# A change to a kernel

A Trainium2 kernel in raw Bass. Each change is traced through the code before it is run; then its result is given, and at the end why.

## The inputs

The reference program's inputs, by name, type and shape:

~~~text
x: float32 [4, 512, 512]
ctx_1024: float32 [4, 512, 256]
mask_BxS2_bf1: bool [4, 512]
L0_attn_Wq_w: float32 [512, 512]
L0_attn_Wq_b: float32 [512]
L0_attn_Wk_w: float32 [32, 512]
L0_attn_Wk_b: float32 [32]
L0_attn_Wv_w: float32 [32, 512]
L0_attn_Wv_b: float32 [32]
L0_xattn_Wq: float32 [128, 256]
L0_xattn_bq: float32 [128]
L0_xattn_Wk: float32 [128, 256]
L0_xattn_bk: float32 [128]
L0_ffn_gate_up_packed: int32 [2816, 64]
L0_ffn_gate_up_scales: float16 [4, 2816]
L0_ffn_down_packed: int32 [512, 176]
L0_ffn_down_scales: float16 [11, 512]
L1_attn_Wqkv_w: float32 [1536, 512]
L1_attn_Wqkv_b: float32 [1536]
L1_attn_out_w: float32 [512, 512]
L1_attn_out_b: float32 [512]
L1_xattn_Wq: float32 [512, 2048]
L1_xattn_Wk: float32 [256, 1024]
L1_xattn_Wv: float32 [256, 1024]
L1_xattn_Wo: float32 [2048, 512]
L1_ffn_Wr: float32 [32, 512]
L1_ffn_U: float32 [32, 512, 16]
L1_ffn_V: float32 [32, 16, 512]
L1_ffn_attr: float32 [32, 32]
L1_ffn_Wa: float32 [1, 32]
~~~

## The kernel

This version passes the check below. Parts that the changes do not touch are left out, as marked.

~~~python
from contextlib import ExitStack
import concourse.bass as bass
from concourse import mybir
P = 128
F32 = mybir.dt.float32
F32R = mybir.dt.float32r
BF16 = mybir.dt.bfloat16
F16 = mybir.dt.float16
I32 = mybir.dt.int32
U32 = mybir.dt.uint32
U8 = mybir.dt.uint8
ALU = mybir.AluOpType
ACT = mybir.ActivationFunctionType
AX = mybir.AxisListType
B, S, D = 4, 512, 512
QT = S // P
T = B * QT
KC = D // P
TOK = B * S
NH, HD = 16, 32
C = 256
CC = C // P
class State:
# ... lines 24 to 37 left out
    def sems(self, *names):
        return [self.sem(n) for n in names]
def tensors(nc, stack):
    def sb(name, shape, dt):
        return stack.enter_context(nc.sbuf_tensor(name, shape, dt))
    def ps(name, shape, dt=F32):
        return stack.enter_context(nc.psum_tensor(name, shape, dt))
# ... lines 45 to 49 left out
    st.x_in = x_in
def layer0_attention(st, *args):
    st.l0_args = args
class Preparation:
    def __init__(self, st, loads, jobs, fills):
        self.st, self.loads, self.jobs, self.fills, self.banks = st, loads, jobs, fills, []
        self.loaded, self.filled, self.turned, self.hi_done, self.lo_done = st.sems(
            "w_loaded", "w_filled", "w_turned", "w_hi", "w_lo")
# ... lines 58 to 65 left out
    def turn(self, pe, j):
        sources, hi, lo = self.jobs[j]
        bank = self.banks[j % len(self.banks)]
# ... lines 69 to 72 left out
        at = 0
        for s in sources:
            rows, cols = s.shape
# ... lines 76 to 120 left out
def norm_to_features(st, name, loads=(), jobs=(), fills=()):
    nc = st.nc
    R = 4
    var_ready, std_ready, chain, xn_ready, turned, hi_done, bank_free = st.sems(
        "var_ready", "std_ready", "norm_chain", "xn_ready", "x_turned", "xT_hi_done", "x_bank_free")
    prep = Preparation(st, loads, jobs, fills)
    with ExitStack() as stack:
        sb, ps = tensors(nc, stack)
# ... lines 129 to 131 left out
        bank = [ps(f"{name}_bank{s}", [P, KC, P]) for s in range(R)]
        prep.banks = [ps(f"{name}_w_bank{s}", [P, 512]) for s in range(R)] if jobs else []
        with nc.Block() as block:
# ... lines 135 to 163 left out
            def _(act):
# ... lines 165 to 168 left out
                for t in range(T):
                    act.wait_ge(turned, t + 1)
                    act.activation(st.xT_hi[:, :, t * P:(t + 1) * P], bank[t % R][:], ACT.Copy).then_inc(hi_done, 1)
            @block.tensor
            def _(pe):
                for j in range(len(jobs)):
                    prep.turn(pe, j)
                for t in range(T):
# ... lines 177 to 181 left out
                    last.then_inc(turned, 1)
def project(st, name, wT_hi, wT_lo, bias, kinds, q_dram, k_dram, v, vh):
# ... lines 184 to 189 left out
    rows = vh * HD
    V_LAG = min(NV, 2)
    projected, hi_done, lo_done, vT_ready, v_turned, v_read = st.sems(
        "projected", "hi_done", "lo_done", "vT_ready", "v_turned", "v_read")
    stored = st.sems("stored_0", "stored_1")
    with ExitStack() as stack:
        sb, ps = tensors(nc, stack)
# ... lines 197 to 199 left out
        bank = [ps(f"{name}_bank{s}", [P, S]) for s in range(2)]
        v_bank = ps(f"{name}_v_bank", [P, QT, P])
        with nc.Block() as block:
            @block.tensor
            def _(pe):
                pe.sem_inc(v_turned, 2)
                with pe.Fori(0, B) as b:
                    def turn_v(n):
                        pe.wait_ge(vT_ready, b * NV + n + 3)
                        pe.wait_ge(v_read, b * NV + n + 1)
# ... lines 210 to 245 left out
            def _(dve):
                dve.sem_inc(lo_done, NQK)
                dve.sem_inc(v_read, 1)
                with dve.Fori(0, B) as b:
                    for f in range(NT):
                        if f >= NQK:
# ... lines 252 to 256 left out
                            last.then_inc(v_read, 1)
# ... lines 258 to 276 left out
class PairAttention:
    R = 6
    def __init__(self, st, stack, name, q_dram, k_dram, v, per_head, out, written_out=0):
        self.written_out = written_out
        self.st, self.q_dram, self.k_dram, self.v, self.per_head, self.out = st, q_dram, k_dram, v, per_head, out
# ... lines 282 to 284 left out
        self.maxed, self.max_read, self.ms_ready, self.mrow_turned, self.mrow_ready, self.scored, self.exp_done = \
            st.sems("maxed", "max_read", "ms_ready", "mrow_turned", "mrow_ready", "scored", "exp_done")
        self.weighed, self.oT_ready, self.turned, self.o_read, self.max_hi_done, self.rden_done, self.on_done = \
            st.sems("weighed", "oT_ready", "turned", "o_read", "max_hi_done", "rden_done", "on_done")
        self.ks_made, self.vs_cleared, self.vs_made, self.v_staged, self.ms_cleared = \
            st.sems("ks_made", "vs_cleared", "vs_made", "v_staged", "ms_cleared")
        self.loaded = st.sems(*(f"qk_loaded_{s}" for s in range(self.R)))
        sb, ps = tensors(st.nc, stack)
# ... lines 293 to 299 left out
        self.on = sb(f"{name}_on", [P, QT, 2, HD], F32)
        self.vs = [sb(f"{name}_vs{s}", [P, QT, 2, self.W], F32) for s in range(2)]
        self.oT = sb(f"{name}_oT", [P, S], F32)
# ... lines 303 to 307 left out
    def rounds(self, eng, body):
        R, NP = self.R, self.NP
# ... lines 310 to 321 left out
    def load(self, sp, p, s):
        b, h = p // (NH // 2), p % (NH // 2)
        cols, rows = bass.ds(b * S, S), bass.ds(h * self.W, self.W)
# ... lines 325 to 327 left out
        for dst, part, src in ((self.qs[s], 0, q_src[0]), (self.ks[s], 2, k_src[0])):
            sp.dma_start(dst[part * HD:part * HD + HD].bitcast(F32), src).then_inc(self.loaded[s], 16)
        for n in range(2):
            sp.dma_start(self.qs[s][(n + 1) * HD:(n + 2) * HD].bitcast(F32), q_src[n]).then_inc(self.loaded[s], 16)
            sp.dma_start(self.ks[s][n * HD:(n + 1) * HD].bitcast(F32), k_src[n]).then_inc(self.loaded[s], 16)
# ... lines 333 to 344 left out
    def maximum(self, pe, p, s, j):
        n, q = j // QT, j % QT
        if j == 0:
            pe.wait_ge(self.loaded[s], 96 // self.R * (p - s) + 96)
# ... lines 349 to 376 left out
    def turn(self, pe, p):
# ... lines 378 to 383 left out
        last.then_inc(self.turned, 1)
    def tensor(self, pe, beside=None):
        R = self.R
# ... lines 387 to 421 left out
    def stage_values(self, pool):
        def stage(p, s):
            b, h = p // (NH // 2), p % (NH // 2) * 2
            reached(pool, self.weighed, p - 1)
            for n in range(2):
                values = self.v[:, bass.ds(b * QT, QT), bass.ds(h + n, 1) if self.per_head else slice(0, 1), :]
# ... lines 428 to 434 left out
    def rows(self, act, p, s):
# ... lines 436 to 439 left out
    def take_oT(self, act, p):
        act.wait_ge(self.weighed, p + 1)
        reached(act, self.turned, p)
        act.activation(self.oT[:], self.o_bank[:], ACT.Copy).then_inc(self.oT_ready, 1)
# ... lines 444 to 478 left out
    def invert(self, dve, p):
        dve.wait_ge(self.turned, p + 1)
        dve.reciprocal(self.rden[:], self.o4[:, :, :, HD:HD + 1]).then_inc(self.rden_done, 1)
    def normalise(self, dve, p):
# ... lines 483 to 485 left out
        dve.tensor_tensor(self.on[:] if self.add else self.dest(p), self.o4[:, :, :, 0:HD],
                          self.rden[:].to_broadcast([P, QT, 2, HD]), ALU.mult).then_inc(self.o_read, 1)
    def add_out(self, dve, p):
        if self.add:
            dve.wait_ge(self.o_read, p + 1)
            dve.tensor_tensor(self.dest(p), self.dest(p), self.on[:], ALU.add).then_inc(self.on_done, 1)
# ... lines 492 to 514 left out
def attend(st, name, q_dram, k_dram, v, per_head, out):
    nc = st.nc
    with ExitStack() as stack:
        att = PairAttention(st, stack, name, q_dram, k_dram, v, per_head, out)
        with nc.Block() as block:
# ... lines 520 to 524 left out
            def _(pe):
# ... lines 526 to 528 left out
                pe.wait_ge(att.ks_made, 1)
# ... lines 530 to 548 left out
    sb, _ = tensors(st.nc, st.ctx)
    st.x = sb("x_res", [P, T, D], F32)
    st.ident = sb("ident", [P, P], F32)
    st.ident_r = sb("ident_r", [P, P], F32R)
def features(st, stack, name):
    st.xT_hi = sb_tensor(st.nc, stack, f"{name}_xT_hi", [P, KC, TOK], F32R)
    st.xT_lo = sb_tensor(st.nc, stack, f"{name}_xT_lo", [P, KC, TOK], F32R)
def column(v):
    return v.rearrange("(p a) -> p a", a=1)
class Ring:
    def __init__(self, st, name, banks, jobs):
        self.st, self.banks, self.jobs = st, banks, jobs
        self.turned, self.hi_done, self.lo_done = st.sems(f"{name}_turned", f"{name}_hi_done", f"{name}_lo_done")
    def turn(self, pe, j):
        sources, hi, lo = self.jobs[j]
        bank = self.banks[j % len(self.banks)]
        reached(pe, self.lo_done, j - len(self.banks) + 1)
        at = 0
        for s in sources:
            rows, cols = s.shape
            last = pe.transpose(bank[0:cols, at:at + rows], s, self.st.ident[0:rows, 0:rows])
            at += rows
        last.then_inc(self.turned, 1)
# ... lines 572 to 575 left out
    def take_hi(self, act, j):
        act.wait_ge(self.turned, j + 1)
# ... lines 578 to 582 left out
    def take_both(self, dve, j):
        dve.wait_ge(self.turned, j + 1)
        dve.tensor_copy(self.jobs[j][1], self.view(j)).then_inc(self.hi_done, 1)
        self.take_lo(dve, j)
class Norm:
    def __init__(self, st, stack, name, xn):
        sb, _ = tensors(st.nc, stack)
        self.st, self.name = st, name
# ... lines 591 to 594 left out
    def begin(self, xn):
        self.xn, self.links, self.groups = xn, 0, {}
        self.chain, self.var_ready, self.std_ready, self.xn_ready = self.st.sems(
# ... lines 598 to 602 left out
    def stats(self, dve, g, tiles):
        for t in range(tiles.start, tiles.stop):
            self.tile_stats(dve, t)
        self.combine(dve, g, tiles)
# ... lines 607 to 620 left out
    def root(self, act, g, tiles):
        act.wait_ge(self.var_ready, g + 1)
        act.activation(self.mv[:, 2, tiles], self.mv[:, 1, tiles], ACT.Sqrt).then_inc(self.std_ready, 1)
    def scales(self, dve, g, known=None):
# ... lines 625 to 631 left out
                          ALU.mult, ALU.add).then_inc(self.xn_ready, 1)
class PackedWeights:
    MAG, SIGN, BASE = 7 << 22, 1 << 31, 124 << 23
    def __init__(self, st, stack, I):
        sb, _ = tensors(st.nc, stack)
# ... lines 637 to 672 stand in the diff
            shift = at - 4 * j
            op = ALU.logical_shift_left if shift >= 0 else ALU.logical_shift_right
            gu_words = self.packed[:].rearrange("p (n c) w -> p c n w", n=2)[:, bass.ds(c, 1), :, :]\
                .rearrange("p a n w -> p (a n) w")
            dn_words = self.dpacked[:, :, bass.ds(c * (P // 8), P // 8)]
# ... lines 678 to 684 left out
    def column_scales(self, dve, c):
        return dve.tensor_copy(self.csc[:, :, 0:2 * KC].rearrange("p r (n k) -> p r n k", n=2),
                               self.scale[:, :, bass.ds(c, 1), 0:2, :].rearrange("p r a n k -> p r (a n) k"))
    def values(self, dve):
        g = self.mag[:].bitcast(F32)
        return dve.scalar_tensor_tensor(self.w32[:], g, 0.25, g, ALU.min, ALU.add)
# ... lines 691 to 693 left out
    def scale_weights(self, act, pieces=range(9)):
        w32, csc = self.w32, self.csc
        for i in pieces:
            part = w32[:, 2, :] if i == 8 else w32[:, i // KC, i % KC * P:(i % KC + 1) * P]
            last = act.activation(part, part, ACT.Identity, bias=csc[:, 1, i:i + 1], scale=csc[:, 0, i:i + 1])
        return last
def batch_tiles(b):
    return slice(b * QT, (b + 1) * QT)
def project_and_attend(st, Wq_w, Wq_b, Wk_w, Wk_b, Wv_w, Wv_b):
    nc, x_in = st.nc, st.x_in
    NF = KC + 1
    q_dram = nc.dram_tensor("l0_q", (2, D, TOK), F32).ap()
    k_dram = nc.dram_tensor("l0_k", (2, HD, TOK), F32).ap()
    NW = D + 2 * HD
    st.carried = ExitStack()
# ... lines 709 to 712 left out
        st.ffn_x = [sb_tensor(nc, under, f"ffn_xA_{part}", [P, 2, KC, S], F32R) for part in ("hi", "lo")]
    later = sb_tensor(nc, st.carried, "fa_raw", [P, 2 * KC * NW])
    with ExitStack() as under:
# ... lines 716 to 718 left out
        k_hi, k_lo = (sb_tensor(nc, under, f"l0_k_{part}", [HD, S], F32R) for part in ("hi", "lo"))
        q_hi, q_lo = ([sb_tensor(nc, under, f"l0_q_{part}{f}", [P, S], F32R) for f in range(KC)]
                      for part in ("hi", "lo"))
    room = 4 * (2 * KC * TOK + 4 * S + 2 * KC * S)
    fa_ctxT = [sb_tensor(nc, st.carried, f"fa_ctxT_{part}", [P, CC, TOK], F32R) for part in ("hi", "lo")]
    fa_wT = [sb_tensor(nc, st.carried, f"fa_wT_{part}", [P, CC, 2 * P], F32R) for part in ("hi", "lo")]
    st.fa_norm = Norm(st, st.carried, "fan", None)
    gate_up_packed, gate_up_scales, down_packed, down_scales = st.ffn_args
    pk = st.packed = PackedWeights(st, st.carried, gate_up_packed.shape[0] // 2)
    st.mix_bytes = 4 * (2 * CC * 2 * P + 13 * T)
    room -= 4 * 2 * CC * TOK + st.mix_bytes + pk.bytes
    st.fa_features = fa_ctxT, fa_wT
    st.fa_raw = (later[:, 0:T * C].rearrange("p (t c) -> p t c", t=T),
                 later[:, T * C:T * C + 2 * C].rearrange("p (n c) -> p n c", n=2))
    ctx_in, fa_Wq, fa_Wk = st.fa_inputs
    with ExitStack() as stack:
        sb, _ = tensors(nc, stack)
# ... lines 736 to 745 stand in the diff
                   st.xT_hi[:, :, t * P:(t + 1) * P], st.xT_lo[:, :, t * P:(t + 1) * P]) for t in range(T)]
        jobs = [([wkv[:, c * P:(c + 1) * P] for c in range(KC)], wT_hi[:, :, D:], wT_lo[:, :, D:])]
        for c in range(KC):
            jobs += [w_jobs[c], x_jobs[c]]
        jobs += x_jobs[KC:]
        ring = Ring(st, "l0r", att.max_bank, jobs)
# ... lines 752 to 758 left out
        fa_ring = Ring(st, "fac", att.max_bank, fa_jobs)
# ... lines 760 to 762 left out
        def last_job(b):
            return job_of(b * QT + QT - 1)
        x_loaded = st.sems(*(f"x_loaded_{b}" for b in range(B)))
        w_loaded, zeroed, made, ident_r_made = st.sems("w_loaded", "ident_zeroed", "ident_made", "ident_r_made")
# ... lines 767 to 774 stand in the diff
        with nc.Block() as block:
            @block.sync
            def _(sp):
                def load_x(b):
                    sp.dma_start(st.x[:, batch_tiles(b), :], x_in[b].rearrange("(q p) d -> p q d", p=P))\
                        .then_inc(x_loaded[b], 16)
                load_x(0)
                sp.dma_start(wkv[0:HD, :], Wk_w).then_inc(w_loaded, 16)
                sp.dma_start(wkv[HD:2 * HD, :], Wv_w).then_inc(w_loaded, 16)
                sp.dma_start(wq, Wq_w.rearrange("(f p) d -> p f d", p=P)).then_inc(w_loaded, 16)
                sp.dma_start(bias[:, 0:KC], Wq_b.rearrange("(f p) -> p f", p=P), allow_slow_non_contiguous=True)\
                    .then_inc(w_loaded, 16)
                for n, w in enumerate((Wk_b, Wv_b)):
                    sp.dma_start(bias[n * HD:(n + 1) * HD, KC:NF], column(w), allow_slow_non_contiguous=True)\
# ... lines 789 to 794 stand in the diff
                    for part, tile in enumerate((k_hi, k_lo)):
                        sp.dma_start(k_dram[part, :, cols], tile[:].bitcast(F32)).then_inc(k_stored, 16)
                    for f in range(KC):
                        sp.wait_ge(lo_done, b * KC + f + 1)
                        for part, tile in enumerate((q_hi, q_lo)):
                            sp.dma_start(q_dram[part, f * P:(f + 1) * P, cols], tile[f][:].bitcast(F32))\
                                .then_inc(q_stored[f], 16)
                    if b == 1:
# ... lines 803 to 805 left out
                        att.first_loads(sp)
# ... lines 807 to 810 left out
                pk.load(sp, gate_up_packed, down_packed, pk_loaded)
# ... lines 812 to 816 left out
                sp.wait_ge(pk_loaded, 32)
            @block.gpsimd
            def _(pool):
                pool.memset(st.ident[:], 0.0).then_inc(zeroed, 1)
                pool.wait_ge(zeroed, 1)
                pool.affine_select(out=st.ident[:], in_=st.ident[:], compare_op=ALU.not_equal, fill=1.0, base=0,
                                   pattern=[[-1, P]], channel_multiplier=1).then_inc(made, 1)
                pool.wait_ge(made, 1)
                att.make_constants(pool)
                pool.wait_ge(v_read, B)
                att.stage_values(pool)
            @block.tensor
            def _(pe):
                def turn_x(t):
                    pe.wait_ge(norm.xn_ready, t + 1)
                    ring.turn(pe, job_of(t))
                def project(b, f):
# ... lines 834 to 842 left out
                    cols = slice(D, D + 2 * HD) if f == 0 else slice((f - 1) * P, f * P)
                    m = 0
                    for c in range(KC):
                        for w, x in ((wT_hi, st.xT_hi), (wT_hi, st.xT_lo), (wT_lo, st.xT_hi)):
                            last = pe.matmul(bank[n % 3][0:cols.stop - cols.start, :], w[:, c, cols],
                                             x[:, c, b * S:(b + 1) * S], start=(m == 0), stop=(m == 3 * KC - 1))
                            m += 1
                    last.then_inc(projected, 1)
# ... lines 851 to 856 stand in the diff
                    last.then_inc(v_turned, 1)
                def maxima(p, tiles):
                    for j in tiles:
                        att.maximum(pe, p, p, j)
                pe.wait_ge(made, 1)
                pe.wait_ge(w_loaded, 16 * 6)
                ring.turn(pe, 0)
                for c in range(KC):
                    ring.turn(pe, 2 * c + 1)
                    turn_x(c)
                for b in range(B - 1):
# ... lines 868 to 870 left out
                    turn_x((b + 1) * QT)
                    project(b, 2)
                    turn_x((b + 1) * QT + 1)
# ... lines 874 to 886 left out
                pe.wait_ge(att.ks_made, 1)
                pe.wait_ge(ident_r_made, 1)
                pe.wait_ge(v_read, B)
# ... lines 890 to 894 left out
                def turn_context(n):
                    if n % 8 >= len(fa_jobs) // 2:
                        return
                    if n == 0:
                        pe.wait_ge(fa_loaded, 48)
                        pe.wait_ge(att.max_read, 8 * att.NP)
# ... lines 901 to 903 left out
            def _(act):
                def take(b, f):
# ... lines 906 to 914 left out
                    act.activation(kv32[:], src[0:2 * HD, :], ACT.Identity, bias=bias[0:2 * HD, KC:NF])
                    reached(act, k_stored, 32 * b)
                    act.activation(k_hi[:], src[0:HD, :], ACT.Identity, bias=bias[0:HD, KC:NF]).then_inc(kv_ready, 1)
                norm.root(act, 0, batch_tiles(0))
                for j in range(last_job(0) + 1):
                    ring.take_hi(act, j)
                for b in range(B - 1):
                    take(b, 0)
                    norm.root(act, b + 1, batch_tiles(b + 1))
                    for f in range(1, NF):
                        take(b, f)
                        for t in AFTER[f]:
                            ring.take_hi(act, job_of((b + 1) * QT + t))
                act.activation(att.warm[:], st.ident[:, 0:1], ACT.Exp)
                for f in range(NF - 1):
# ... lines 930 to 936 stand in the diff
                        if p == first:
                            act.wait_ge(pk_csc, 1)
                            act.wait_ge(pk_f, 1)
                            act.wait_ge(pk_consts, 2)
                        last = pk.scale_weights(act, range(3 * (p - first), 3 * (p - first) + 3))
                        if p == first + 2:
                            last.then_inc(pk_scaled, 1)
                    if p == att.NP - 1:
                        st.fa_norm.root(act, 0, batch_tiles(0))
                att.scalar(act, scale_first_weights)
            @block.vector
            def _(dve):
                def k_low(b):
                    dve.wait_ge(kv_ready, b + 1)
                    dve.tensor_tensor(k_lo[:], kv32[0:HD, :], k_hi[:].bitcast(F32), ALU.subtract)\
                        .then_inc(klo_done, 1)
                def q_low(b, f):
                    dve.wait_ge(hi_done, b * KC + f + 1)
                    dve.scalar_tensor_tensor(q_lo[f][:], bank[(b * NF + f + 1) % 3][:], bias[:, f:f + 1],
# ... lines 956 to 961 stand in the diff
                def prepare(b):
                    dve.wait_ge(x_loaded[b], 16)
                    norm.stats(dve, b, batch_tiles(b))
                def normalise(b):
                    norm.scales(dve, b)
                    for t in range(b * QT, (b + 1) * QT):
                        if b:
                            dve.wait_ge(ring.turned, job_of(t - QT) + 1)
                        norm.normalise(dve, t)
                def reduces(p, tiles):
                    for j in tiles:
                        att.reduce(dve, p, p, j)
                dve.wait_ge(made, 1)
                dve.tensor_copy(st.ident_r[:], st.ident[:]).then_inc(ident_r_made, 1)
# ... lines 976 to 1007 left out
                def unpack_first(p):
                    last = att.NP
                    if p == 2:
                        for row, value in enumerate((4.0, -1.0)):
                            dve.memset(pk.csc[:, row, 2 * KC:], value).then_inc(pk_consts, 1)
                    elif p == 3:
                        dve.wait_ge(pk_loaded, 32)
                        pk.unpack(dve, 0, 0, range(4))
                    elif p == 4:
                        pk.unpack(dve, 0, 0, range(4, 8)).then_inc(pk_mag_in, 1)
                    elif p == 5:
                        pk.unpack(dve, 0, 1, range(4))
                    elif p == last - 14:
                        pk.unpack(dve, 0, 1, range(4, 8)).then_inc(pk_sgn, 1)
# ... lines 1022 to 1029 stand in the diff
                        dve.wait_ge(pk_mag, 1)
                        pk.values(dve).then_inc(pk_f, 1)
                    elif p == last - 11:
                        dve.wait_ge(pk_f, 1)
                        pk.unpack(dve, 1, 0, range(4))
                    elif p == last - 10:
                        pk.unpack(dve, 1, 0, range(4, 8)).then_inc(pk_mag_in, 1)
                    elif p == last - 9:
                        dve.wait_ge(pk_mag_in, 2)
                        pk.exponents(dve)
                    elif p == last - 7:
                        dve.wait_ge(pk_scaled, 1)
                        dve.wait_ge(pk_sgn, 1)
                        pk.put_signs(dve).then_inc(pk_ready, 1)
                    elif p == last - 6:
                        dve.wait_ge(pk_ready, 1)
# ... lines 1046 to 1054 left out
def load_context(st, ctx_in, ctxT_hi, ctxT_lo, more_loads, more_jobs, name):
    with ExitStack() as stack:
        sb, _ = tensors(st.nc, stack)
        raw = sb(f"{name}_ctx", [P, T, C], F32)
# ... lines 1059 to 1064 left out
    st.fa_inputs = ctx_in, Wq, Wk
    st.fa_biases = bq, bk
def mix_by_context(st, bq, bk):
    nc = st.nc
    assert S == D
    with ExitStack() as stack:
        sb, ps = tensors(nc, stack)
# ... lines 1072 to 1076 left out
        norm = st.fa_norm
# ... lines 1078 to 1089 left out
        b_loaded, worked, work_read, hi_done, scored, nmax_ready, exp_done, rden_done, prob_ready = st.sems(
            "b_loaded", "worked", "work_read", "hi_done", "scored", "nmax_ready", "exp_done", "rden_done", "prob_ready")
        pk = st.packed
        pk.norm.begin([t[:] for t in pk.xn])
        mag_in, mag_ready, sgn_ready, f_ready, csc_ready, scaled = st.sems(
            "mag_in", "mag_ready", "sgn_ready", "f_ready", "csc_ready", "scaled")
        jobs, at = [], {}
# ... lines 1097 to 1117 left out
        with nc.Block() as block:
            @block.sync
            def _(sp):
                for n, vec in enumerate((bq, bk)):
                    sp.dma_start(bias[:, n:n + 1], column(vec), allow_slow_non_contiguous=True).then_inc(b_loaded, 16)
                sp.wait_ge(b_loaded, 32)
            @block.tensor
            def _(pe):
# ... lines 1126 to 1143 left out
                def turn_x(b, q):
                    pe.wait_ge(norm.xn_ready, b * QT + q + 1)
                    ring.turn(pe, at["x", b, q])
                def turn_next(q):
                    pe.wait_ge(pk.norm.xn_ready, q + 1)
# ... lines 1149 to 1152 left out
                def mix(b, t):
                    if t == 0:
                        pe.wait_ge(ring.lo_done, at["a", b, QT - 1] + 1)
# ... lines 1156 to 1175 left out
                for b in range(B):
                    more = b + 1 < B
# ... lines 1178 to 1184 left out
                    if more:
                        energies(b + 1, 0)
                    turn_attention(b, 3)
                    if more:
# ... lines 1189 to 1191 left out
                    if more:
                        energies(b + 1, 3)
                    else:
                        turn_next(0)
                        turn_next(1)
                    mix(b, 1)
                    if not more:
# ... lines 1199 to 1211 stand in the diff
                    if b == 0:
                        act.wait_ge(b_loaded, 32)
                    act.wait_ge(worked, qk_use(b, n) + 1)
                    act.activation(hi[n][:], work[n][:], ACT.Identity, bias=bias[:, n:n + 1]).then_inc(hi_done, 1)
                def exponential(b, q):
# ... lines 1217 to 1219 left out
                def normalise(b):
                    act.wait_ge(rden_done, b + 1)
                    for q in range(QT):
                        act.activation(prob[b % 2][:, q, :], prob[b % 2][:, q, :], ACT.Identity,
                                       scale=rden[:, q:q + 1]).then_inc(prob_ready, 1)
                take_qk(0, 0)
                ring.take_hi(act, at["x", 0, 0])
                take_qk(0, 1)
                ring.take_hi(act, at["x", 0, 1])
# ... lines 1229 to 1236 left out
                for b in range(B):
                    more = b + 1 < B
                    if more:
                        take_qk(b + 1, 0)
                    ring.take_hi(act, at["a", b, 0])
                    if more:
                        take_qk(b + 1, 1)
                    for k in range(1, QT):
                        ring.take_hi(act, at["a", b, k])
                    if b == 1:
                        act.wait_ge(csc_ready, 1)
                        act.wait_ge(f_ready, 1)
                        pk.scale_weights(act, range(4))
                    elif b == 2:
                        pk.scale_weights(act, range(4, 9)).then_inc(scaled, 1)
                    if more:
# ... lines 1253 to 1263 stand in the diff
            def _(dve):
                def take_qk(b, n):
                    dve.wait_ge(hi_done, 2 * b + n + 1)
                    dve.scalar_tensor_tensor(lo[n][:], work[n][:], bias[:, n:n + 1], hi[n][:].bitcast(F32),
                                             ALU.add, ALU.subtract).then_inc(work_read, 1)
# ... lines 1269 to 1277 left out
                def normalise(b):
                    norm.scales(dve, b - 1, batch_tiles(0) if b == 0 else None)
                    for q in range(QT):
                        if b:
                            dve.wait_ge(ring.turned, at["x", b - 1, q] + 1)
# ... lines 1283 to 1287 left out
                def take_down():
                    j = at["w", 2]
                    dve.wait_ge(ring.turned, j + 1)
                    dve.tensor_copy(pk.dn[:], ring.view(j)).then_inc(ring.lo_done, 1)
                    dve.sem_inc(ring.hi_done, 1)
                def normalise_next(b):
                    pk.norm.scales(dve, b)
                    for q in range(QT):
                        if b:
                            dve.wait_ge(ring.turned, at["f", q] + 1)
# ... lines 1298 to 1312 left out
                for b in range(B):
                    more = b + 1 < B
                    if more:
                        take_qk(b + 1, 0)
                    ring.take_lo(dve, at["a", b, 0])
                    if more:
                        take_qk(b + 1, 1)
                    for k in range(1, QT):
                        ring.take_lo(dve, at["a", b, k])
                        if b == 1:
                            if k == 1:
                                dve.wait_ge(f_ready, 1)
                            pk.unpack(dve, 2, 0, (2 * k - 2, 2 * k - 1))
                    if more:
                        for q in range(3):
                            maximum(b + 1, q)
                        add(b, 0)
                        maximum(b + 1, 3)
# ... lines 1331 to 1341 stand in the diff
                            ring.take_lo(dve, at["x", b + 1, q])
# ... lines 1343 to 1353 stand in the diff
                        ring.take_lo(dve, at["f", 0])
                        ring.take_lo(dve, at["f", 1])
                        add(b, 1)
                        ring.take_lo(dve, at["f", 2])
                        ring.take_lo(dve, at["f", 3])
                        normalise_next(1)
                        add(b, 2)
                        for t in range(2 * QT, 3 * QT):
                            pk.norm.tile_stats(dve, t)
# ... lines 1363 to 1365 left out
    st.ffn_args = args
# ... lines 1367 to 1369 left out
def four_bit_ffn(st):
    nc, pk = st.nc, st.packed
    NC, w32 = pk.NC, pk.w32
    with ExitStack() as stack:
        sb, ps = tensors(nc, stack)
# ... lines 1375 to 1397 left out
        mag_in, mag_ready, sgn_ready, csc_ready, f_ready, scaled, w_ready, turned, w_hi, turn_read = st.sems(
            "mag_in", "mag_ready", "sgn_ready", "csc_ready", "f_ready", "scaled", "w_ready", "turned",
            "w_hi", "turn_read")
        ysc_ready, y_turned, y_kept = st.sems("ysc_ready", "y_turned", "y_kept")
# ... lines 1402 to 1405 left out
        norm = pk.norm
        norm.begin([t[:] for t in pk.xn])
        gu_done, silu_done, h_ready, h_hi_done, h_lo_done, y_done, y_read, y_zero, sq_done, ms_ready, rms_ready = \
            st.sems("gu_done", "silu_done", "h_ready", "h_hi_done", "h_lo_done", "y_done", "y_read", "y_zero",
# ... lines 1410 to 1418 left out
        with nc.Block() as block:
# ... lines 1420 to 1423 left out
            def _(pe):
                def turn_weights(c, n):
# ... lines 1426 to 1435 left out
                    last.then_inc(turned, 1)
                def gate_up(c, s, b, n, m0, m1):
                    bank = (g_bank, u_bank)[n][b % 2]
# ... lines 1439 to 1448 left out
                def down(c, s, b, t):
# ... lines 1450 to 1460 left out
                def turn_y(t):
                    b = t // QT
                    if t % QT == 0:
                        pe.wait_ge(y_read, KC * (B * (NC - 1) + b + 1) + 2)
                        if t == 0:
                            pe.wait_ge(w_hi, 3 * NC)
# ... lines 1467 to 1472 left out
                def chunk(c, s):
                    known = isinstance(c, int)
                    more = not (known and c == NC - 1)
                    pe.wait_ge(turn_read, 2 * c + 4)
                    for b in range(B):
# ... lines 1478 to 1482 left out
                        def finished(t):
                            if b >= 2 and not more:
                                turn_y(QT * (b - 2) + t)
                            elif known and c == 0 and b < B - 1:
                                if b:
                                    pe.wait_ge(norm.xn_ready, QT * (b - 1) + t + 1)
# ... lines 1489 to 1505 left out
                pe.sem_inc(turned, 3)
# ... lines 1507 to 1520 left out
            def _(act):
# ... lines 1522 to 1524 left out
                def scale_weights(c):
                    act.wait_ge(csc_ready, c + 1)
                    act.wait_ge(f_ready, c + 1)
                    pk.scale_weights(act).then_inc(scaled, 1)
                def take_hi(c, s, n):
                    act.wait_ge(turned, 3 * c + n + 1)
# ... lines 1531 to 1541 left out
                def chunk(c, s):
                    more = not (isinstance(c, int) and c == NC - 1)
# ... lines 1544 to 1593 left out
            def _(dve):
# ... lines 1595 to 1598 left out
                for sem in (mag_ready, csc_ready, f_ready, sgn_ready, w_ready):
                    dve.sem_inc(sem, 2)
                dve.sem_inc(mag_in, 3)
                def magnitudes(c):
                    dve.wait_ge(f_ready, c)
# ... lines 1604 to 1607 left out
                def values(c):
                    dve.wait_ge(scaled, c)
                    pk.column_scales(dve, c).then_inc(csc_ready, 1)
                    dve.wait_ge(mag_ready, c + 1)
                    dve.wait_ge(turned, 3 * c)
                    pk.values(dve).then_inc(f_ready, 1)
# ... lines 1614 to 1649 left out
                def chunk(c, s):
                    known = isinstance(c, int)
                    more = not (known and c == NC - 1)
# ... lines 1653 to 1697 left out
                def normalise(b):
                    for q in range(QT):
                        if b > 1:
                            dve.wait_ge(ring.turned, QT * (b - 2) + q + 1)
# ... lines 1702 to 1733 left out
        last = eng_pe.transpose(bank[:, c * P:(c + 1) * P], source[:, c * P:(c + 1) * P], ident)
    return last
def layer1_attention(st, Wqkv_w, Wqkv_b, out_w, out_b):
    nc = st.nc
    kinds = ["q"] * KC + ["k"] * KC + ["v"] * KC
    q_dram = nc.dram_tensor("l1_q", (2, D, TOK), F32).ap()
    k_dram = nc.dram_tensor("l1_k", (2, D, TOK), F32).ap()
    with ExitStack() as outer:
        sb, _ = tensors(nc, outer)
# ... lines 1743 to 1746 left out
        with ExitStack() as stack:
# ... lines 1748 to 1752 left out
            raw = v[:].rearrange("p t h d -> p (t h d)").rearrange("p (f d) -> p f d", d=D)
# ... lines 1754 to 1766 left out
def sb_tensor(nc, stack, name, shape, dt=F32):
    return stack.enter_context(nc.sbuf_tensor(name, shape, dt))
def output_projection(st, ao, w_hi, w_lo, bias):
    nc = st.nc
    with ExitStack() as stack:
        sb, ps = tensors(nc, stack)
# ... lines 1773 to 1776 left out
        bank = [ps(f"op_bank{s}", [P, D]) for s in range(2)]
        copied, turned, hi_done, lo_done, done, read, biased = st.sems(
            "op_copied", "op_turned", "op_hi", "op_lo", "op_done", "op_read", "op_biased")
        with nc.Block() as block:
# ... lines 1781 to 1786 left out
            def _(pe):
                def turn_a(t, s):
                    pe.wait_ge(copied, t + 1)
                    pe.wait_ge(lo_done, t + 1)
                    turn_tile(pe, turn[s], a32[s], st.ident[:]).then_inc(turned, 1)
# ... lines 1792 to 1810 left out
            def _(act):
                act.sem_inc(done, 2)
                with act.Fori(0, T // 2) as j:
                    for s in range(2):
                        t = 2 * j + s
                        act.wait_ge(turned, t + 1)
# ... lines 1817 to 1819 left out
            def _(dve):
# ... lines 1821 to 1830 left out
                def add(t, s):
# ... lines 1832 to 1834 left out
                    dve.tensor_tensor(xt, bank[s][:], xt, ALU.add).then_inc(read, 1)
# ... lines 1836 to 1847 left out
def routed_mixture(st, Wr, U, V, attr, Wa, out):
    nc = st.nc
    NS, R = Wr.shape[0], U.shape[2]
# ... lines 1851 to 1854 left out
        sb, ps = tensors(nc, stack)
# ... lines 1856 to 2118 left out
def cross_attention(st, ctx_in, mask, Wq, Wk, Wv, Wo):
    nc = st.nc
    HX = 128
# ... lines 2122 to 2125 left out
    scale = HX ** -0.5
    with ExitStack() as stack:
        sb, ps = tensors(nc, stack)
# ... lines 2129 to 2134 left out
        PIECE = KC // 2 * NR * HX
        assert PIECE == 2 * CC * HX == D
        raw = [sb(f"xa_raw{n}", [P, PIECE], F32) for n in range(2)]
# ... lines 2138 to 2185 left out
        with nc.Block() as block:
            @block.sync
            def _(sp):
                def load(g):
                    for i, n in enumerate(STAGING):
# ... lines 2191 to 2197 left out
                        elif i < 3:
                            rows = slice((i - 1) * D // 2, i * D // 2)
# ... lines 2200 to 2211 left out
            def _(pool):
# ... lines 2213 to 2215 left out
                def split_weights(g):
                    loaded = ((64 * g + 32, 0), (32 * g + 16, 1), (64 * g + 48, 0), (32 * g + 32, 1), (64 * g + 64, 0))
# ... lines 2218 to 2549 left out
        st = State(nc, ctx)
# ... lines 2551 to 2575 left out
~~~

## The check

Each version is built for the chip and then run in the instruction-level simulator with its race detector on. The run must end, and the outputs must be finite and agree with the reference within bounds. A version can fail by a data race, a semaphore race, a deadlock, NaN or inf, wrong values, a read of memory that it has not written, or a refusal by the build. The simulator fills memory that was never written with NaN and refuses most reads of bytes that still belong to an earlier tile.

## Change 1, to the kernel above

~~~diff
--- before.py
+++ after.py
@@ -637,36 +637,43 @@
         self.NC = NC = I // P
         self.packed = sb("ffn_packed", [P, 2 * NC, D // 8], I32)
         self.dpacked = sb("ffn_dpacked", [P, KC, I // 8], I32)
-        raw = sb("ffn_raw_scales", [P, 160], F16)
-        self.gu_raw = raw[:, 0:2 * NC * KC].rearrange("p (k f) -> p k f", k=KC)
-        self.dn_raw = raw[:, 2 * NC * KC:3 * NC * KC].rearrange("p (c o) -> p c o", o=KC)
         self.scale = sb("ffn_scale", [P, 2, NC, 3, KC], F32)
         self.csc = sb("ffn_csc", [P, 2, 3 * KC], F32)
         self.mag = sb("ffn_mag", [P, 3, D], I32)
         self.sgn = sb("ffn_sgn", [P, 3, D], I32)
         self.w32 = sb("ffn_w32", [P, 3, D], F32)
+        self.scale_rows = 2 * NC * KC, NC * KC
         self.gu_hi = sb("ffn_gu_hi0", [P, 2, KC, P], F32R)
         self.gu_lo = sb("ffn_gu_lo0", [P, 2, KC, P], F32R)
         self.dn = sb("ffn_dn0", [P, D], F32R)
         self.xn = [sb(f"ffn_xn{q}", [P, D], F32) for q in range(QT)]
         self.norm = Norm(st, stack, "ffn", None)
-        self.bytes = 4 * (2 * NC * D // 8 + KC * I // 8 + 80 + 6 * NC * KC + 6 * KC + 9 * D + 4 * KC * P + D + QT * D
+        self.bytes = 4 * (2 * NC * D // 8 + KC * I // 8 + 6 * NC * KC + 6 * KC + 9 * D + 4 * KC * P + D + QT * D
                           + 13 * T)
     def load(self, sp, gate_up, down, loaded):
         sp.dma_start(self.packed[:], gate_up.rearrange("(f p) w -> p f w", p=P)).then_inc(loaded, 16)
         sp.dma_start(self.dpacked[:], down.rearrange("(o p) w -> p o w", p=P)).then_inc(loaded, 16)
-    def load_scales(self, act, gate_up, down, loaded):
-        for k in range(KC):
-            act.dma_start(self.gu_raw[:, k, :], gate_up[k].rearrange("(f p) -> p f", p=P),
-                          allow_slow_non_contiguous=True).then_inc(loaded, 16)
-        for o in range(KC):
-            act.dma_start(self.dn_raw[:, :, o], down[:, o * P:(o + 1) * P].rearrange("c p -> p c"),
-                          allow_slow_non_contiguous=True).then_inc(loaded, 16)
-    def make_scales(self, dve, made):
-        gu = self.gu_raw.rearrange("p k (n c) -> p c n k", n=2)
+    def scale_tile(self, part, converted):
+        return self.scale_room[converted][0:self.scale_rows[part], part * P:(part + 1) * P]
+    def load_scales(self, sp, gate_up, down, loaded):
+        sp.dma_start(self.scale_tile(0, False), gate_up.rearrange("k (f p) -> (k f) p", p=P)).then_inc(loaded, 16)
+        sp.dma_start(self.scale_tile(1, False), down.rearrange("c (o p) -> (c o) p", p=P)).then_inc(loaded, 16)
+    def convert_scales(self, dve, converted):
+        for part in range(2):
+            dve.tensor_copy(self.scale_tile(part, True), self.scale_tile(part, False)).then_inc(converted, 1)
+    def turn_scales(self, pe, bank, ident):
+        at = 0
+        for part, rows in enumerate(self.scale_rows):
+            last = pe.transpose(bank[:, at:at + rows], self.scale_tile(part, True), ident[0:rows, 0:rows])
+            at += rows
+        return last
+    def make_scales(self, dve, turned, made):
+        n = self.scale_rows[0]
+        gu = turned[:, 0:n].rearrange("p (k n c) -> p c n k", k=KC, n=2)
         for row, by in enumerate((4.0, -1.0)):
             dve.tensor_scalar(self.scale[:, row, :, 0:2, :], gu, by, None, ALU.mult).then_inc(made, 1)
-        dve.tensor_copy(self.scale[:, 0, :, 2, :], self.dn_raw).then_inc(made, 1)
+        dve.tensor_copy(self.scale[:, 0, :, 2, :], turned[:, n:n + self.scale_rows[1]]
+                        .rearrange("p (c o) -> p c o", o=KC)).then_inc(made, 1)
     def unpack(self, dve, c, part, pieces=range(8)):
         dst, keep, at = ((self.mag, self.MAG, 22), (self.sgn, self.SIGN - (1 << 32), 28))[part]
         for j in pieces:
@@ -736,10 +743,13 @@
         sb("l0_rest", [P, room // 4], F32)
         v = sb("l0_v", [P, T, 1, HD], F32)
         bias = sb("l0_bias", [P, NF], F32)
+        scales = sb("l0_scales", [P, sum(pk.scale_rows)], F32)
         att = PairAttention(st, stack, "l0s", q_dram, k_dram, v, False, st.x, written_out=2)
         wq = att.pT[:, 0, :, :]
+        pk.scale_room = att.on[:].rearrange("p q n d -> p (q n d)").bitcast(F16), att.oT
         norm = Norm(st, stack, "l0n", [att.pT[:, 1, s, :] for s in range(QT)])
         bank, v_bank = att.score_bank, att.t_bank
+        scale_bank = v_bank[:, 2 * HD * QT:]
         w_jobs = [([wq[:, f, c * P:(c + 1) * P] for f in range(KC)], wT_hi[:, c, 0:D], wT_lo[:, c, 0:D])
                   for c in range(KC)]
         x_jobs = [([norm.xn[t % QT][:, c * P:(c + 1) * P] for c in range(KC)],
@@ -767,8 +777,8 @@
         projected, kv_ready, klo_done, hi_done, lo_done, v_turned, v_read = st.sems(
             "projected", "kv_ready", "klo_done", "hi_done", "lo_done", "v_turned", "v_read")
         k_stored, fa_loaded = st.sems("k_stored", "fa_loaded")
-        pk_loaded, pk_scales_loaded, pk_scales_made, pk_consts, pk_mag_in, pk_mag, pk_sgn, pk_csc, pk_f, pk_scaled, \
-            pk_ready = st.sems("pk_loaded", "pk_scales_loaded", "pk_scales_made", "pk_consts", "pk_mag_in", "pk_mag",
+        pk_loaded, pk_scales_loaded, pk_scales_converted, pk_scales_made, pk_consts, pk_mag_in, pk_mag, pk_sgn, pk_csc, pk_f, pk_scaled, \
+            pk_ready = st.sems("pk_loaded", "pk_scales_loaded", "pk_scales_converted", "pk_scales_made", "pk_consts", "pk_mag_in", "pk_mag",
                                "pk_sgn", "pk_csc", "pk_f", "pk_scaled", "pk_ready")
         st.fa_norm.begin(None)
         q_stored = st.sems(*(f"q_stored_{f}" for f in range(KC)))
@@ -789,6 +799,7 @@
                         .then_inc(w_loaded, 16)
                 for b in range(1, B):
                     load_x(b)
+                pk.load_scales(sp, gate_up_scales, down_scales, pk_scales_loaded)
                 for b in range(B):
                     cols = slice(b * S, (b + 1) * S)
                     sp.wait_ge(klo_done, b + 1)
@@ -851,6 +862,9 @@
                 def turn_v(b):
                     pe.wait_ge(kv_ready, b + 1)
                     reached(pe, v_read, b)
+                    if b == 2:
+                        pe.wait_ge(pk_scales_converted, 2)
+                        pk.turn_scales(pe, scale_bank, st.ident)
                     for q in range(QT):
                         last = pe.transpose(v_bank[:, q * 2 * HD:(q + 1) * 2 * HD], kv32[:, q * P:(q + 1) * P],
                                             st.ident[0:2 * HD, 0:2 * HD])
@@ -930,7 +944,6 @@
                     take(B - 1, f)
                 att.rows(act, 0, 0)
                 take(B - 1, NF - 1)
-                pk.load_scales(act, gate_up_scales, down_scales, pk_scales_loaded)
                 def scale_first_weights(p):
                     first = att.NP - 11
                     if first <= p < first + 3:
@@ -956,6 +969,11 @@
                                              q_hi[f][:].bitcast(F32), ALU.add, ALU.subtract).then_inc(lo_done, 1)
                 def take_v(b):
                     dve.wait_ge(v_turned, b + 1)
+                    if b == 1:
+                        dve.wait_ge(pk_scales_loaded, 32)
+                        pk.convert_scales(dve, pk_scales_converted)
+                    elif b == 2:
+                        dve.tensor_copy(scales[:], scale_bank[:, 0:sum(pk.scale_rows)])
                     dve.tensor_copy(v[:, batch_tiles(b), 0, :],
                                     v_bank[:, 0:QT * 2 * HD].rearrange("p (q d) -> p q d", q=QT)[:, :, HD:])\
                         .then_inc(v_read, 1)
@@ -1022,8 +1040,8 @@
                     elif p == last - 13:
                         dve.wait_ge(pk_mag_in, 1)
                         pk.exponents(dve).then_inc(pk_mag, 1)
-                        dve.wait_ge(pk_scales_loaded, 16 * 2 * KC)
-                        pk.make_scales(dve, pk_scales_made)
+                        dve.wait_ge(v_read, B)
+                        pk.make_scales(dve, scales, pk_scales_made)
                     elif p == last - 12:
                         dve.wait_ge(pk_scales_made, 3)
                         pk.column_scales(dve, 0).then_inc(pk_csc, 1)
@@ -1199,13 +1217,10 @@
                         turn_next(2)
                         turn_next(3)
                     mix(b, 2)
-                    if more:
-                        turn_x(b + 1, 0)
-                        turn_x(b + 1, 1)
                     mix(b, 3)
                     if more:
-                        turn_x(b + 1, 2)
-                        turn_x(b + 1, 3)
+                        for q in range(QT):
+                            turn_x(b + 1, q)
             @block.scalar
             def _(act):
                 def take_qk(b, n):
@@ -1253,11 +1268,13 @@
                         for q in range(QT):
                             exponential(b + 1, q)
                         norm.root(act, b, batch_tiles(b + 1))
+                        if b == 2:
+                            pk.norm.root(act, 0, batch_tiles(0))
                         normalise(b + 1)
                         for q in range(QT):
                             ring.take_hi(act, at["x", b + 1, q])
-                        if b:
-                            pk.norm.root(act, b - 1, batch_tiles(b - 1))
+                    else:
+                        pk.norm.root(act, 1, batch_tiles(1))
                 for q in range(QT):
                     ring.take_hi(act, at["f", q])
             @block.vector
@@ -1331,11 +1348,6 @@
                         norm.stats(dve, b, batch_tiles(b + 1))
                         invert(b + 1)
                         add(b, 1)
-                        if b == 0:
-                            pk.column_scales(dve, 1).then_inc(csc_ready, 1)
-                            pk.values(dve).then_inc(f_ready, 1)
-                        else:
-                            pk.norm.stats(dve, b - 1, batch_tiles(b - 1))
                         normalise(b + 1)
                         add(b, 2)
                         for q in range(2):
@@ -1343,11 +1355,16 @@
                         add(b, 3)
                         for q in range(2, QT):
                             ring.take_lo(dve, at["x", b + 1, q])
-                        if b == 1:
+                        if b == 0:
+                            pk.column_scales(dve, 1).then_inc(csc_ready, 1)
+                            pk.values(dve).then_inc(f_ready, 1)
+                        elif b == 1:
                             pk.unpack(dve, 2, 0, (6, 7)).then_inc(mag_in, 1)
                         elif b == 2:
                             dve.wait_ge(scaled, 1)
                             pk.put_signs(dve)
+                        if b:
+                            pk.norm.stats(dve, b - 1, batch_tiles(b - 1))
                     else:
                         normalise_next(0)
                         add(b, 0)
~~~

### Trace

1. The diff, in order.
   - PackedWeights: drops `ffn_raw_scales` (`[P,160]` F16) and its 80 words in `self.bytes`; adds `scale_rows`, `scale_tile`, `convert_scales`, `turn_scales`; rewrites `load_scales` and `make_scales`.
   - Layer-0 setup: adds `l0_scales`; `scale_room` is `att.on` viewed as F16, plus `att.oT`; `scale_bank` is `v_bank` from column 256.
   - Semaphores: adds `pk_scales_converted`.
   - SP: issues `load_scales` after the x loads; the ACT call goes.
   - PE: `turn_v(2)` also turns the scales.
   - DVE: `take_v(1)` converts, `take_v(2)` copies out, step `last - 13` waits for `v_read`.
   - Mix, PE: all four `turn_x` follow `mix(b, 3)`.
   - Mix, ACT: `pk.norm.root` goes to b=2 and b=3.
   - Mix, DVE: scales, values and `pk.norm.stats` go to the end of the iteration.

2. Shapes. The old raw tile needed 12·NC ≤ 160, so NC ≤ 13. Rows are 8·NC ≤ 104 and 4·NC ≤ 52, both within 128 partitions. `att.on` is 4·2·32 = 256 words, so 512 F16 columns; the two tiles use columns 0:256. `oT` is `[P,512]` F32, again columns 0:256. Scale columns total at most 156. Starting at 256 they end by 412. `o4` indexes QT, 2 and up to column HD of the same bank, and `W` stands in left-out lines; 412 columns of fp32 are 1648 bytes, inside a 2 KiB bank if `t_bank` is a full bank, whose declaration is left out.

3. Is the layout preserved? The old gate/up view held index f = n·NC + c for each k. The new DRAM view `"k (f p) -> (k f) p"` gives row k·2NC + f. After the transpose that is the column, and `"p (k n c) -> p c n k"` splits it as k, n, c. For k=1, n=1, c=0 both sides name column 3·NC. Down: row c·KC + o, read as `"p (c o)"`. Correct. The transpose has input `[rows,128]`, identity `[rows,rows]`, output `[128,rows]`, all F32, the same form as `Ring.turn`. F16 values widen exactly.

4. Operand legality. The F16 tile is read from SBUF by DVE and written as F32 to SBUF. PE reads SBUF and writes PSUM in fp32. DVE copies PSUM to SBUF with one PSUM input. The DMA goes F16 to F16, with no cast, on SP; the Trainium skill's DMA page ties only casts and accumulation to GpSimd. The narrowing `bitcast(F16)` follows a contiguous rearrange of a whole tile.

5. Does the load complete, and can it hang? SP issues two DMAs, +16 each, before its first `klo_done` wait. DVE waits for 32, the full total, so no partial count is trusted. The SP instructions ahead of them have no printed wait. `take_v(1)` then increments `pk_scales_converted` to 2 before its own `v_read` increment to 2. PE at `turn_v(2)` needs `v_read` 2 and converted 2; both come from the same earlier DVE call. No cycle.

6. Does PE write the bank while DVE reads it? `turn_v(2)` first does `reached(pe, v_read, b)`, so `take_v(1)` has finished reading columns 0:256. Then it writes columns 256 on, then the v columns, and `last.then_inc(v_turned, 1)` takes the count to 3. The skill's TensorE page says matmuls complete in program order, so this covers the scale transposes. DVE at `take_v(2)` waits for 3.

7. The copy into `scales` carries no increment. Could `turn_v(3)` meet it in the same bank? PE waits for `v_read` 3, incremented by the following DVE copy. The skill's PSUM page calls the VectorE queue strict FIFO, so the earlier read precedes that completion. The same argument orders the `scales` write: `make_scales` waits for `v_read` ≥ B = 4, raised by `take_v(3)`. That closes the same-engine read after write too, which a bare program order would not.

8. Who else touches `on` and `oT`? ACT writes `oT` after `weighed` ≥ 1, a PE increment behind the scale transposes. DVE writes `on` in `normalise`, after PE's `turned`, with the conversion already acknowledged through converted, then `v_turned`. The left-out attention setup lines could alias either tile; no printed line does.

9. Space. The raw tile took 320 bytes, and `self.bytes` falls by 4·80 = 320, so `room` and `l0_rest` grow by the same and the overlay on the `under` area stays aligned. `l0_scales` adds 48·NC ≤ 624 bytes. The total cannot be formed. `pk` tiles move down 320 bytes; they are written by `pk.load` and DVE and ACT attention steps, after the projection; the guarding SP waits are left out.

10. Mix, PE order. Can `mix(b,3)` before `turn_x` lock? DVE goes `add(b,2)`, `take_lo` x 0 and 1, `add(b,3)`, `take_lo` 2 and 3. `take_lo` 0 now waits behind `mix(b,3)`. Even if mix had one output bank it would need only `add(b,2)`, which DVE issues earlier. Ring job order is unchanged. `turn_x` 2 may need `take_lo` 0, which depends on nothing later. Closed.

11. Mix, roots.
    - b=1: DVE ends with `pk.norm.stats(0)`, `var_ready` 1.
    - b=2: ACT's root(0) needs 1, already produced. DVE waits `scaled` 1, which ACT raises early in b=2, before its exponentials, then `stats(1)`, `var_ready` 2.
    - b=3: ACT takes the `a` tiles, then root(1) needs 2. DVE's `normalise_next(0)` needs `std_ready` 1, and `normalise_next(1)` needs 2; both arrive in time, since root(1) waits on nothing that DVE does after `normalise_next(0)`.

    `stats(0)` reads x rows whose adds ended in b=0, and `stats(1)` rows of b=1.

12. Mix, weights. `column_scales` and `values` at the end of b=0 raise `csc_ready` and `f_ready` to 1. ACT waits for both in b=1, and DVE's `unpack(dve, 2, 0, ...)` waits `f_ready` before it overwrites `mag`. Both were later than their producers before and remain so; ACT's b=0 work does not wait for them.

13. Weighing. No fault followed from a printed line. The riskiest new access is the use of the upper half of the v bank; `reached(pe, v_read, b)` before it and the `v_read` increment after the scale copy close it. Residual risk lies in left-out aliases, in up to 624 bytes of new SBUF, and in the narrowing bitcast. The forecast is that the version passes.

Verdict before the run: it passes the check (chance of passing: 83 in 100).

### Result

The version passed the check. It also gave the right result on a Trainium2 chip.

## Why change 1 passed

A near version deadlocked:

~~~text
DeadlockException: Deadlock detected!
simulate(): machine quiescent with 34 timeline(s) still parked — deadlock:
  core 0 I-16111: parked on SemWait { wait: SyncWait { sync_type: semaphore, id: 105, ant_name: Some("scored_6"), wait_mode: sem_ge_reg, wait_value: None, wait_reg: Some("SP_tmp_294") }, receive_overhead_ns: 0 }
  core 0 I-16126: parked on SemWait { wait: SyncWait { sync_type: semaphore, id: 107, ant_name: Some("weighed_8"), wait_mode: sem_ge_reg, wait_value: None, wait_reg: Some("Pool_tmp_453") }, receive_overhead_ns: 8 }
[cut]
~~~

From that version to this one:

~~~diff
--- before.py
+++ after.py
@@ -1041,4 +1041,6 @@
                         dve.wait_ge(pk_mag_in, 1)
                         pk.exponents(dve).then_inc(pk_mag, 1)
+                        dve.wait_ge(v_read, B)
+                        pk.make_scales(dve, scales, pk_scales_made)
                     elif p == last - 12:
                         dve.wait_ge(pk_scales_made, 3)
~~~

The removed `pk.load_scales(act, ...)` and the replaced `pk_scales_loaded` wait rearrange the whole supply of scales, and its consumer still runs `dve.wait_ge(pk_scales_made, 3)` at `last - 12`. The rule comes from the code: a semaphore wait needs enough increments. `pk.make_scales(dve, scales, pk_scales_made)` at `last - 13` gives exactly three, two `tensor_scalar` calls and one `tensor_copy`. It is the only printed producer.

The near version lacks that call and `dve.wait_ge(v_read, B)`. DVE would stop at the wait for 3, so its later attention work never comes. The message shows waits on `scored_6` and `weighed_8` parked. These are likely downstream of the stopped DVE; the printed part does not name `pk_scales_made`. The wait on `v_read` needs 4, which `take_v` supplies once per batch, so restoring it adds no cycle.

The other delicate place is the shared v bank. `reached(pe, v_read, b)` holds the scale transposes until the earlier v read is done. The transposes precede `last.then_inc(v_turned, 1)`, and the skill's TensorE page says matmuls complete in program order. The copy into `scales` precedes the v copy that increments `v_read`, on a queue that the skill's PSUM page calls strict FIFO. A version without those waits was not run.

The trace in hindsight. The forecast was right. Steps 5 to 7 decided the data path: load total 32, converted 2, `v_turned` 3, `v_read` 4. The trace never matched the three increments in `make_scales` to `dve.wait_ge(pk_scales_made, 3)`, the link whose loss hung the near version. Step 9, "pk tiles move down 320 bytes", is false for `packed` and `dpacked`, which are made before the removed tile and do not lie above it. The pass settles for this build the SBUF growth of 48·NC bytes and the narrowing `bitcast(F16)`, and shows no race from hidden aliases in the simulator. Steps 2, 8, 9 and 10 rested partly on left-out lines: the `t_bank` declaration, the attention setup, the guarding SP waits and the body of `mix`.

To carry over. When a change moves or rewrites a helper that signals a semaphore, confirm that the helper is still called before the wait and that its increments add up to the awaited count, here three for `pk_scales_made`.
